# A change to a kernel

A Trainium2 kernel in Tile for eight cores. Each change is traced through the code before it is run; then its result is given, and at the end why.

## The inputs

From the reference program:

~~~python
kernel_name = 'mk_xattn_ffn_d1_seqx_r4_647808'
~~~

The reference program's inputs, by name, type and shape, before any split over the cores:

~~~text
x: bfloat16 [64, 128, 256]
ctx_1024: bfloat16 [64, 128, 256]
L0_xattn_igate_w: bfloat16 [8, 768]
L0_xattn_igate_b: bfloat16 [8]
L0_xattn_fgate_w: bfloat16 [8, 768]
L0_xattn_fgate_b: bfloat16 [8]
L0_xattn_ln_scale: bfloat16 [256]
L0_ffn_w1: bfloat16 [1024, 256]
L0_ffn_conv_w: bfloat16 [1024, 1, 3]
L0_ffn_conv_b: bfloat16 [1024]
L0_ffn_w2: bfloat16 [256, 1024]
~~~

## The kernel

This version passes the check below.

~~~python
import math
import ml_dtypes
import numpy as np
from concourse import bass, mybir
from concourse.libnrt import PhysicalAddress
from concourse.replica_groups import get_dma_mask_from_physical, logical_to_physical_core_id
AX = ("core_a", "core_b", "hbm")
BF = mybir.dt.bfloat16
F32 = mybir.dt.float32
F16 = mybir.dt.float16
I16 = mybir.dt.int16
ALU = mybir.AluOpType
ACT = mybir.ActivationFunctionType
AXL = mybir.AxisListType
ET = mybir.EngineType
NB = 8
GB = 4
FB = 2
NP = NB // FB
NH = 8
DH = 32
D = 256
HID = 1024
MAGIC = 1536.0
def input_shard_spec():
    return {"x": (AX, None, None), "ctx_1024": (AX, None, None)}
def _merge(*gens):
    todo = []
    for order, chunks in enumerate(gens):
        for i, c in enumerate(chunks):
            todo.append(((i + 0.5) / len(chunks), order, c))
    for _, _, c in sorted(todo, key=lambda t: (t[0], t[1])):
        c()
def kernel(tc, ins, outs):
    nc = tc.nc
    V, S, G, T = nc.vector, nc.scalar, nc.gpsimd, nc.tensor
    x, ctx, out = ins["x"], ins["ctx_1024"], outs[0]
    bf = ml_dtypes.bfloat16
    r = np.arange(128)
    head = np.array([4 * (n % 2) + 2 * (n // 4) + (n // 2) % 2 for n in range(NH)])
    maskh = (r[:, None] % 8 == head[None, :]).astype(np.float32)
    negm = np.where(r[:, None] <= r[None, :], 0.0, -1e30)
    cls = (r // 8) % 4
    sel = np.stack([cls == 3, cls < 2, (cls == 2) * 1.0 - (cls == 3) * 1.0, cls == 1, (cls > 1) * -1.0, (cls == 0) * 1.0 - (cls == 1) * 1.0], 1)
    c_all = nc.inline_tensor(np.concatenate([
        np.concatenate([np.eye(128), maskh, negm], 1).astype(bf),
        np.concatenate([np.eye(128), sel], 1).astype(np.float32).view(bf),
        np.eye(128).astype(np.float16).view(bf)], 1))
    cpool = tc.tile_pool(name="const", bufs=1)
    wpool = tc.tile_pool(name="work", bufs=2)
    ppool = tc.tile_pool(name="psum", bufs=2, space=bass.MemoryType.PSUM)
    dpool = tc.tile_pool(name="dram", bufs=1, space=bass.MemoryType.DRAM)
    with cpool as cp, wpool as wp, ppool as pp, dpool as dp:
        def aux(shape, dt, name):
            return pp.tile(shape, dt, name=name, tag="aux", bufs=2)
        cst = cp.tile([128, 660], BF, name="cst")
        idb, mskh, neg = cst[:, 0:128], cst[:, 128:136], cst[:, 136:264]
        cft = cst[:, 264:532].bitcast(F32)
        idh = cst[:, 532:660].bitcast(F16)
        idf = cft[:, 0:128]
        alp, bet, gam, alp2, bet2, gam2 = (cft[:, 128 + i:129 + i] for i in range(6))
        xa = [cp.tile([128, n, D], BF, name=f"xa{i}") for i, n in enumerate((FB, FB, 2 * FB))]
        ca = [cp.tile([128, n, D], BF, name=f"ca{i}") for i, n in enumerate((FB, FB, 2 * FB))]
        xs = [xa[0][:], xa[1][:], xa[2][:, 0:FB], xa[2][:, FB:2 * FB]]
        cx = [ca[0][:], ca[1][:], ca[2][:, 0:FB], ca[2][:, FB:2 * FB]]
        xr = x[:, :, :].rearrange("b p d -> p b d")
        cr = ctx[:, :, :].rearrange("b p d -> p b d")
        wgr = cp.tile([64, 768], BF, name="wgr")
        gbr = cp.tile([128, 2], BF, name="gbr")
        w1s = cp.tile([128, 8, D], BF, name="w1s")
        w2s = cp.tile([128, 2, HID], BF, name="w2s")
        cbb = cp.tile([128, 8], BF, name="cbb")
        lnb = cp.tile([128, D], BF, name="lnb")
        cwd = dp.tile([3, HID], BF, name="cwd")
        cwb = cp.tile([128, 3, HID], BF, name="cwb")
        ld = nc.sync.dma_start
        def load(i, lo, hi):
            ld(out=xa[i][:], in_=xr[:, lo:hi])
            ld(out=ca[i][:], in_=cr[:, lo:hi])
        load(0, 0, FB)
        ld(out=cst[:], in_=c_all[:, :])
        for i, nm in enumerate(("igate", "fgate")):
            src = ins[f"L0_xattn_{nm}_w"][:, :].unsqueeze(0).to_broadcast([4, 8, 768])
            ld(out=wgr[32 * i:32 * i + 32, :], in_=src)
        load(1, FB, 2 * FB)
        for i, nm in enumerate(("igate", "fgate")):
            src = ins[f"L0_xattn_{nm}_b"][:].rearrange("(o n u) -> o n u", o=1, u=1).to_broadcast([16, 8, 1])
            ld(out=gbr[:, i:i + 1], in_=src)
        ld(out=w1s[:], in_=ins["L0_ffn_w1"][:, :].rearrange("(m p) d -> p m d", p=128))
        ld(out=cwd[:], in_=ins["L0_ffn_conv_w"][:, :, :].rearrange("h o j -> (o j) h"))
        load(2, 2 * FB, 4 * FB)
        ld(out=lnb[:], in_=ins["L0_xattn_ln_scale"][:].rearrange("(o n) -> o n", o=1).to_broadcast([128, D]))
        ld(out=cwb[:].rearrange("p j h -> p (j h)"), in_=cwd[:].rearrange("j h -> (j h)").rearrange("(o n) -> o n", o=1).to_broadcast([128, 3 * HID]))
        ld(out=cbb[:], in_=ins["L0_ffn_conv_b"][:].rearrange("(m p) -> p m", p=128))
        ld(out=w2s[:], in_=ins["L0_ffn_w2"][:, :].rearrange("(m p) d -> p m d", p=128))
        S.preload_act_table_set("natural_log_exp_and_others")
        ones = cp.tile([128, 128], BF, name="ones")
        G.memset(ones[:], 1.0)
        onesf = cp.tile([128, 128], F32, name="onesf")
        G.memset(onesf[:], 1.0)
        mhalf = cp.tile([128, 2], F32, name="mhalf")
        G.memset(mhalf[:], -0.5)
        lnc = cp.tile([128, 1], F32, name="lnc")
        G.memset(lnc[:], 0.5 * math.log(DH))
        epsc = cp.tile([128, 1], F32, name="epsc")
        G.memset(epsc[:], 1e-5)
        mag = cp.tile([128, 1], F32, name="mag")
        G.memset(mag[:], -MAGIC)
        vaug = [cp.tile([128, FB, NH, DH + 2], BF, name=f"vaug{g}") for g in range(NP)]
        for t in vaug:
            G.memset(t[:, :, :, DH:DH + 1], 1.0)
            G.memset(t[:, :, :, DH + 1:DH + 2], -1.0)
        xqTs = [cp.tile([128, 2, FB, 130], BF, name=f"xqT{g}") for g in range(2)]
        for t in xqTs:
            G.memset(t[:, :, :, 0:1], 0.0)
            G.memset(t[:, :, :, 129:130], 0.0)
        cbf = cp.tile([128, 8], F32, name="cbf")
        wg = cp.tile([128, 6, 64], BF, name="wg")
        gbf = cp.tile([128, 2], F32, name="gbf")
        def gate_weights():
            pw = aux([128, 6, 64], BF, "pw")
            for k in range(6):
                T.transpose(pw[:, k], wgr[:, k * 128:(k + 1) * 128], idb[0:64, 0:64])
            S.copy(wg[:], pw[:])
        qT = [cp.tile([128, FB, 2, 128], BF, name=f"qT{g}") for g in range(NP)]
        kT = [cp.tile([128, FB, 2, 128], BF, name=f"kT{g}") for g in range(NP)]
        lnq = {}
        def ln1(g):
            h = {}
            def ctxt():
                pt = pp.tile([128, FB, 2, 128], BF, name="pt", tag="mm")
                for f in range(FB):
                    for k in range(2):
                        T.transpose(pt[:, f, k], cx[g][:, f, k * 128:(k + 1) * 128], idb)
                S.copy(kT[g][:], pt[:])
            def stats():
                mv = wp.tile([128, FB, 2], F32, name="mv1")
                st = wp.tile([128, FB, 6], F32, name="st1")
                for f in range(FB):
                    V.bn_stats(st[:, f], xs[g][:, f])
                for f in range(FB):
                    V.bn_aggr(mv[:, f], st[:, f])
                rs = wp.tile([128, FB], F32, name="rs1")
                if g < 2:
                    S.activation(rs[:], mv[:, :, 1], ACT.Ln, bias=epsc[:])
                    S.activation(rs[:], rs[:], ACT.Exp, scale=-0.5)
                else:
                    G.tensor_scalar(rs[:], mv[:, :, 1], 1e-5, 0.0, op0=ALU.add, op1=ALU.add)
                    G.tensor_tensor(rs[:], rs[:], mhalf[:], op=ALU.pow)
                h["mv"], h["rs"] = mv, rs
            def apply():
                q = wp.tile([128, FB, D], BF, name="q")
                for f in range(FB):
                    V.tensor_scalar(q[:, f], xs[g][:, f], h["mv"][:, f, 0:1], h["rs"][:, f:f + 1], op0=ALU.subtract, op1=ALU.mult)
                h["q"] = q
            def trans():
                q = h["q"]
                pt = pp.tile([128, FB, 2, 128], BF, name="pt", tag="mm")
                for f in range(FB):
                    for k in range(2):
                        T.transpose(pt[:, f, k], q[:, f, k * 128:(k + 1) * 128], idb)
                S.copy(qT[g][:], pt[:])
            def va():
                G.tensor_copy(vaug[g][:, :, :, 0:DH], cx[g].rearrange("p f (h e) -> p f h e", h=NH))
            return [ctxt, stats, apply, trans, va]
        Dm = [cp.tile([128, 2, 2, FB, 256], BF, name=f"Dm{g}") for g in range(NP)]
        en = [cp.tile([128, GB, NH], F32, name=f"en{g}") for g in range(2)]
        def gates(g):
            h = {}
            def c0():
                if g == 0:
                    V.tensor_copy(gbf[:], gbr[:])
                pz = aux([128, 2, 128], F32, "pz")
                for ty in (1, 0):
                    for k in range(6):
                        for bb in range(GB):
                            T.matmul(pz[32 * bb:32 * bb + 32, ty], lhsT=wg[:, k, 32 * ty:32 * ty + 32], rhs=(qT if k < 2 else kT)[g * 2 + bb // FB][:, bb % FB, k % 2], start=(k == 0), stop=(k == 5))
                ab = wp.tile([128, 128], F32, name="ab")
                S.activation(ab[:], pz[:, 1], ACT.Abs, bias=gbf[:, 1:2])
                S.activation(ab[:], ab[:], ACT.Exp, scale=-1.0)
                S.activation(ab[:], ab[:], ACT.Ln, bias=1.0)
                z0 = wp.tile([128, 128], F32, name="z0")
                V.tensor_scalar(z0[:], pz[:, 1], gbf[:, 1:2], 0.0, op0=ALU.add, op1=ALU.min)
                h.update(pz=pz, ab=ab, z0=z0)
            def c0b():
                pz, ab, z0 = h["pz"], h["ab"], h["z0"]
                cs = wp.tile([128, 128], F32, name="cs")
                V.tensor_tensor_scan(cs[:], z0[:], ab[:], 0.0, op0=ALU.add, op1=ALU.subtract)
                a = wp.tile([128, 128], F32, name="a")
                V.scalar_tensor_tensor(a[:], pz[:, 0], gbf[:, 0:1], cs[:], op0=ALU.add, op1=ALU.subtract)
                h.update(cs=cs, a=a)
            def c1():
                cs, a = h["cs"], h["a"]
                Mt = wp.tile([128, 128], F32, name="Mt")
                V.tensor_tensor_scan(Mt[:], a[:], a[:], -3.0e38, op0=ALU.max, op1=ALU.max)
                at = wp.tile([128, 128], F32, name="at")
                S.activation(at[:], a[:], ACT.Identity, scale=alp2, bias=bet2)
                mt = wp.tile([128, 128], F32, name="mt")
                S.activation(mt[:], Mt[:], ACT.Identity, scale=alp, bias=bet)
                Mh = wp.tile([128, 128], BF, name="Mh")
                V.tensor_copy(Mh[:], Mt[:])
                ah = wp.tile([128, 128], BF, name="ah")
                V.tensor_copy(ah[:], a[:])
                Rb = wp.tile([128, 1, 128], BF, name="Rb")
                V.scalar_tensor_tensor(Rb[:, 0], Mh[:], gam, mt[:], op0=ALU.mult, op1=ALU.add)
                Rms = []
                for hf in range(2):
                    Rm = wp.tile([128, NH // 2, 128], BF, name=f"Rm{hf}")
                    V.tensor_tensor(Rm[:], Rb[:].to_broadcast([128, 4, 128]), mskh[:, 4 * hf:4 * hf + 4].unsqueeze(2).to_broadcast([128, 4, 128]), op=ALU.mult)
                    Rms.append(Rm)
                Lb = wp.tile([128, 128], BF, name="Lb")
                V.scalar_tensor_tensor(Lb[:], ah[:], gam2, at[:], op0=ALU.mult, op1=ALU.add)
                V.tensor_tensor(cs[:], cs[:], Mt[:], op=ALU.add)
                h.update(Rm=Rms, Lb=Lb)
            def c3():
                pm = aux([128, GB, NH], F32, "pm")
                T.matmul(pm[:], lhsT=h["cs"][:], rhs=idf.rearrange("p (b c h) -> p b c h", b=GB, c=4)[:, :, 0], start=True, stop=True)
                S.activation(en[g][:], pm[:], ACT.Exp, scale=-1.0, bias=lnc[:])
                G.tensor_scalar(en[g][:], en[g][:], 1e-6 * math.sqrt(DH), 0.0, op0=ALU.add, op1=ALU.add)
            def dm(u, hf):
                def run():
                    for f in range(FB):
                        pd = pp.tile([128, 512], F32, name="pd", tag="mm")
                        p0 = 32 * (2 * u + f)
                        T.matmul(pd[:], lhsT=idb, rhs=neg.unsqueeze(1).to_broadcast([128, 4, 128]), start=True, stop=False)
                        T.matmul(pd[:], lhsT=h["Lb"][p0:p0 + 32], rhs=h["Rm"][hf][p0:p0 + 32], start=False, stop=True)
                        S.activation(Dm[g * 2 + u][:, hf, :, f], pd[:].rearrange("p (i s) -> p i s", i=2), ACT.Exp)
                return run
            return [c0, c0b, c1, dm(0, 0), dm(0, 1), c3, dm(1, 0), dm(1, 1)]
        mw, wts = {}, {}
        W1 = cp.tile([128, 2, 3, HID], BF, name="W1")
        W2 = cp.tile([128, 8, D], BF, name="W2")
        def wmean(nm, w, u):
            def run():
                if u == 0:
                    mw[nm] = cp.tile([128, 2], F32, name=f"sa{nm}")
                junk = wp.tile([128, 1024], BF, name="junk", bufs=1)
                S.activation(junk[:], w[:].rearrange("p m d -> p (m d)")[:, 1024 * u:1024 * u + 1024], ACT.Abs, accum_out=mw[nm][:, u:u + 1])
            return run
        def wscale(nm):
            def run():
                sa = mw[nm]
                ps = aux([128, 1], F32, "ps")
                for u in range(2):
                    T.matmul(ps[:], lhsT=onesf[:], rhs=sa[:, u:u + 1], start=(u == 0), stop=(u == 1))
                m_ = cp.tile([128, 1], F32, name=f"mw{nm}")
                V.tensor_scalar(m_[:], ps[:], 1.0 / (HID * D), 1e-5, op0=ALU.mult, op1=ALU.max)
                mr = cp.tile([128, 1], F32, name=f"mr{nm}")
                V.reciprocal(mr[:], m_[:])
                mw[nm] = (m_, mr)
            return run
        def wtern(nm, w):
            def run():
                wt = cp.tile([128, 2048], F16, name=f"wt{nm}")
                V.tensor_scalar(wt[:], w[:].rearrange("p m d -> p (m d)"), mw[nm][1][:], MAGIC, op0=ALU.mult, op1=ALU.add)
                V.tensor_scalar(wt[:], wt[:], MAGIC - 1.0, MAGIC + 1.0, op0=ALU.max, op1=ALU.min)
                wts[nm] = wt
            return run
        w1T = cp.tile([128, 2, HID], BF, name="w1T")
        def w1trans(k):
            def run():
                wt = wts["1"][:].rearrange("p (m d) -> p m d", m=8)
                pt = pp.tile([128, 8, 128], F16, name="ptw", tag="mm")
                for m in range(8):
                    T.transpose(pt[:, m], wt[:, m, k * 128:(k + 1) * 128], idh)
                S.activation(w1T[:, k], pt[:].rearrange("p m h -> p (m h)"), ACT.Identity, bias=mag[:])
            return run
        def w1fold(k, j):
            def run():
                eng = G if j == 2 else V
                eng.tensor_tensor(W1[:, k, j], w1T[:, k], cwb[:, j], op=ALU.mult)
            return run
        def w2trans(half):
            def run():
                wt = wts["2"][:].rearrange("p (m d) -> p m d", m=2)
                pt = pp.tile([128, 4, 2, 128], F16, name="ptv", tag="mm")
                for kk in range(4):
                    k = half * 4 + kk
                    for m in range(2):
                        T.transpose(pt[:, kk, m], wt[:, m, k * 128:(k + 1) * 128], idh)
                S.activation(W2[:, half * 4:(half + 1) * 4], pt[:].rearrange("p k m d -> p k (m d)"), ACT.Identity, bias=mag[:])
            return run
        ys = [cp.tile([128, FB, D], BF, name=f"ys{g}") for g in range(NP)]
        x2s, mxs = {}, {}
        def attn(g, fast=False):
            h = {}
            def qkm(hf):
                def run():
                    pq = pp.tile([128, 2, FB, 2, 128], F32, name="pq", tag="qk")
                    for f in range(FB):
                        for j in range(2):
                            for i2 in range(2):
                                p0 = 32 * (2 * hf + i2)
                                T.matmul(pq[:, i2, f, j], lhsT=kT[g][p0:p0 + 32, f, j], rhs=qT[g][p0:p0 + 32, f, j], start=True, stop=True)
                    h[hf] = pq
                return run
            def cm(hf):
                def run():
                    if hf == 0:
                        h["C"] = wp.tile([128, 2, 2, FB, 256], BF, name="C")
                    V.tensor_tensor(h["C"][:, hf].rearrange("p i f s -> p i (f s)"), h[hf][:].rearrange("p i f j s -> p i (f j s)"), Dm[g][:, hf].rearrange("p i f s -> p i (f s)"), op=ALU.mult)
                return run
            def num(f):
                def run():
                    pn = aux([128, NH, DH + 2], F32, "pn")
                    for n in range(NH):
                        i, j = n % 4, n // 4
                        T.matmul(pn[:, n], lhsT=h["C"][:, i // 2, i % 2, f, j * 128:(j + 1) * 128], rhs=vaug[g][:, f, n], start=True, stop=True)
                    h["pn", f] = pn
                return run
            def norm():
                b = g * FB
                eps = 1e-6 * math.sqrt(DH)
                den = wp.tile([128, FB, NH, 1], F32, name="den")
                hS = wp.tile([128, FB, NH, DH], F32, name="hS")
                h["hS"] = hS
                for sg in range(2):
                    for f in range(FB):
                        other = en[b // GB][:, b % GB + f] if sg == 0 else den[:, f, :, 0]
                        V.scalar_tensor_tensor(den[:, f, :, 0], h["pn", f][:, :, DH + sg], eps, other, op0=ALU.add, op1=ALU.max)
                V.reciprocal(den[:], den[:])
                if fast:
                    for f in range(FB):
                        V.tensor_tensor(hS[:, f], h["pn", f][:, :, 0:DH], den[:, f].to_broadcast([128, NH, DH]), op=ALU.mult)
                    return
                sh = wp.tile([128, 2, FB], F32, name="sh")
                h["sh"] = sh
                junk = wp.tile([128, D], BF, name="junk2")
                for f in range(FB):
                    V.tensor_tensor_reduce(hS[:, f], h["pn", f][:, :, 0:DH], den[:, f].to_broadcast([128, NH, DH]), 1.0, 0.0, ALU.mult, ALU.add, sh[:, 0, f:f + 1])
                    S.activation(junk[:], hS[:, f].rearrange("p h e -> p (h e)"), ACT.Square, accum_out=sh[:, 1, f:f + 1])
            def stat():
                h["r"], h["nmr"] = moments(h["sh"], True)
            def apply():
                t = wp.tile([128, FB, D], F32, name="t1")
                for f in range(FB):
                    S.activation(t[:, f], h["hS"][:, f].rearrange("p h e -> p (h e)"), ACT.Identity, scale=h["r"][:, f:f + 1], bias=h["nmr"][:, f:f + 1])
                    G.tensor_tensor(t[:, f], t[:, f], lnb[:], op=ALU.mult)
                h["t"] = t
            def resid():
                x2 = wp.tile([128, FB, D], F32, name="x2", bufs=4)
                mx = wp.tile([128, 2, FB], F32, name="mx")
                junk = wp.tile([128, D], BF, name="junk2")
                for f in range(FB):
                    V.tensor_tensor_reduce(x2[:, f], h["t"][:, f], xs[g][:, f], 1.0, 0.0, ALU.add, ALU.add, mx[:, 0, f:f + 1])
                    S.activation(junk[:], x2[:, f], ACT.Square, accum_out=mx[:, 1, f:f + 1])
                x2s[g], mxs[g] = x2, mx
            def fstat():
                h["mv"], h["r"] = bn_moments([h["hS"][:, f].rearrange("p h e -> p (h e)") for f in range(FB)])
            def fapply():
                t = wp.tile([128, FB, D], F32, name="t1")
                for f in range(FB):
                    V.scalar_tensor_tensor(t[:, f], h["hS"][:, f].rearrange("p h e -> p (h e)"), h["mv"][:, f, 0:1], lnb[:], op0=ALU.subtract, op1=ALU.mult)
                h["t"] = t
            def fresid():
                x2 = wp.tile([128, FB, D], F32, name="x2", bufs=4)
                for f in range(FB):
                    V.scalar_tensor_tensor(x2[:, f], h["t"][:, f], h["r"][:, f:f + 1], xs[g][:, f], op0=ALU.mult, op1=ALU.add)
                x2s[g] = x2
            head = [qkm(0), cm(0), qkm(1), cm(1), num(0), num(1), norm]
            return head + ([fstat, fapply, fresid] if fast else [stat, apply, resid])
        def bn_moments(rows):
            mv = wp.tile([128, FB, 2], F32, name="mv2")
            rr = wp.tile([128, FB], F32, name="rr2")
            st = wp.tile([128, FB, 6], F32, name="st2")
            for f in range(FB):
                V.bn_stats(st[:, f], rows[f])
            for f in range(FB):
                V.bn_aggr(mv[:, f], st[:, f])
            S.activation(rr[:], mv[:, :, 1], ACT.Ln, bias=epsc[:])
            S.activation(rr[:], rr[:], ACT.Exp, scale=-0.5)
            return mv, rr
        def moments(s, full):
            nm = wp.tile([128, FB], F32, name="nm_")
            v = wp.tile([128, FB], F32, name="v_")
            q = wp.tile([128, FB], F32, name="q_")
            V.tensor_scalar(nm[:], s[:, 0], -1.0 / D, 0.0, op0=ALU.mult, op1=ALU.add)
            V.tensor_scalar(v[:], s[:, 1], 1.0 / D, 1e-5, op0=ALU.mult, op1=ALU.add)
            V.tensor_tensor(q[:], nm[:], nm[:], op=ALU.mult)
            V.tensor_tensor(v[:], v[:], q[:], op=ALU.subtract)
            rr = wp.tile([128, FB], F32, name="r_")
            G.tensor_tensor(rr[:], v[:], mhalf[:], op=ALU.pow)
            if full:
                V.tensor_tensor(nm[:], nm[:], rr[:], op=ALU.mult)
            return rr, nm
        def quant(g, fast=False):
            h = {}
            def c0():
                c = wp.tile([128, FB, D], F32, name="c")
                h["am"] = wp.tile([128, FB], F32, name="amx")
                if fast:
                    mv, h["r"] = bn_moments([x2s[g][:, f] for f in range(FB)])
                    for f in range(FB):
                        V.tensor_scalar(c[:, f], x2s[g][:, f], mv[:, f, 0:1], None, op0=ALU.subtract)
                else:
                    h["r"], nm = moments(mxs[g], False)
                    for f in range(FB):
                        S.activation(c[:, f], x2s[g][:, f], ACT.Identity, bias=nm[:, f:f + 1])
                V.tensor_reduce(h["am"][:], c[:], axis=AXL.X, op=ALU.max, apply_absolute_value=True)
                h["c"] = c
            def c1():
                rr = h["r"]
                d = wp.tile([128, 3, FB], F32, name="d_")
                V.tensor_tensor(d[:, 0], h["am"][:], rr[:], op=ALU.mult)
                V.tensor_scalar(d[:, 0], d[:, 0], 1e-5, 1.0 / 127.0, op0=ALU.max, op1=ALU.mult)
                V.reciprocal(d[:, 1], d[:, 0])
                V.tensor_tensor(d[:, 1], d[:, 1], rr[:], op=ALU.mult)
                V.tensor_scalar(d[:, 2], d[:, 0], mw["1"][0][:], None, op0=ALU.mult)
                h["d"] = d
            def c2():
                d = h["d"]
                ch = wp.tile([128, FB, D], F16, name="ch")
                xq = wp.tile([128, FB, D], BF, name="xq")
                for f in range(FB):
                    V.tensor_scalar(ch[:, f], h["c"][:, f], d[:, 1, f:f + 1], MAGIC, op0=ALU.mult, op1=ALU.add)
                    (V if fast else G).tensor_scalar(xq[:, f], ch[:, f], -MAGIC, d[:, 2, f:f + 1], op0=ALU.add, op1=ALU.mult)
                h["xq"] = xq
            def c3():
                pt = aux([128, 2, FB, 128], BF, "ptq")
                for f in range(FB):
                    for k in range(2):
                        T.transpose(pt[:, k, f], h["xq"][:, f, k * 128:(k + 1) * 128], idb)
                S.copy(xqTs[g % 2][:, :, :, 1:129], pt[:])
            return [c0, c1, c2, c3]
        hss, bufd = {}, {}
        def ffn1(g, fs=(0, 1)):
            lo, hi = fs[0], fs[-1] + 1
            n = (hi - lo) * 128
            def tile(m):
                def run():
                    if m == 0 and lo == 0:
                        hss[g] = wp.tile([128, 8, FB * 128], BF, name="hs")
                    ph = pp.tile([128, n], F32, name="ph", tag="mm")
                    i = 0
                    for j in range(3):
                        for k in range(2):
                            T.matmul(ph[:], lhsT=W1[:, k, j, m * 128:(m + 1) * 128], rhs=xqTs[g % 2][:, k, lo:hi, j:j + 128], start=(i == 0), stop=(i == 5))
                            i += 1
                    S.activation(hss[g][:, m, lo * 128:hi * 128], ph[:], ACT.Silu, bias=cbf[:, m:m + 1])
                return run
            return [tile(m) for m in range(8)]
        def ffn2(g, fs=(0, 1)):
            h = {}
            lo, nf = fs[0], len(fs)
            n = nf * 128
            tail = nf == 1
            def buf(name, k, dt, bufs):
                if lo == 0:
                    bufd[name] = wp.tile([128, k, FB * 128], dt, name=name, bufs=bufs)
                return bufd[name][:, :, lo * 128:lo * 128 + n]
            def c0():
                hs = hss[g][:, :, lo * 128:lo * 128 + n]
                ha = buf("ha", 8, I16, 1)
                for u in range(2):
                    V.tensor_scalar(ha[:, 4 * u:4 * u + 4], hs[:, 4 * u:4 * u + 4].bitcast(I16), 0x7FFF, None, op0=ALU.bitwise_and)
                h["hb"] = ha.bitcast(BF)
            def c1():
                hb = h["hb"]
                f1 = buf("f1", 4, BF, 1)
                V.tensor_tensor(f1, hb[:, 0:4], hb[:, 4:8], op=ALU.max)
                V.tensor_tensor(f1[:, 0:2], f1[:, 0:2], f1[:, 2:4], op=ALU.max)
                f3 = wp.tile([128, nf, 128], BF, name=f"f3{n}")
                V.tensor_tensor(f3[:].rearrange("p f t -> p (f t)"), f1[:, 0], f1[:, 1], op=ALU.max)
                pf = aux([128, nf, 128], BF, "pf")
                for f in range(nf):
                    T.transpose(pf[:, f], f3[:, f], idb)
                h["pf"] = pf
            def c2():
                am = wp.tile([128, nf], F32, name=f"am2{n}")
                V.tensor_reduce(am[:], h["pf"][:], axis=AXL.X, op=ALU.max)
                V.tensor_scalar(am[:], am[:], 1e-5, 1.0 / 127.0, op0=ALU.max, op1=ALU.mult)
                sb = wp.tile([128, nf, 1], BF, name=f"sb{n}")
                with nc.allow_low_precision(reason="bf16 quantisation scale, the same one dequantises"):
                    V.reciprocal(sb[:, :, 0], am[:])
                dg = wp.tile([128, nf, 128], BF, name=f"dg{n}")
                (V if tail else G).tensor_tensor(dg[:], idb.unsqueeze(1).to_broadcast([128, nf, 128]), sb[:].to_broadcast([128, nf, 128]), op=ALU.mult)
                iv = wp.tile([128, nf], F32, name=f"iv{n}")
                V.reciprocal(iv[:], sb[:, :, 0])
                V.tensor_scalar(iv[:], iv[:], mw["2"][0][:], None, op0=ALU.mult)
                pb = aux([128, n], F32, "pb")
                T.matmul(pb[:], lhsT=ones[:], rhs=dg[:].rearrange("p f t -> p (f t)"), start=True, stop=True)
                sbc = wp.tile([128, 1, n], BF, name=f"sbc{n}")
                S.copy(sbc[:, 0], pb[:])
                h.update(iv=iv, sbc=sbc)
            def c3():
                hi = buf("hi", 8, I16, 1)
                hq = buf("hq", 8, BF, 2)
                for u in range(2):
                    sl = slice(4 * u, 4 * u + 4)
                    V.tensor_tensor(hi[:, sl], hss[g][:, sl, lo * 128:lo * 128 + n], h["sbc"][:].to_broadcast([128, 4, n]), op=ALU.mult)
                    if tail:
                        V.tensor_copy(hq[:, sl], hi[:, sl])
                    elif u == 0:
                        G.tensor_copy(hq[:, sl], hi[:, sl])
                    else:
                        S.copy(hq[:, sl], hi[:, sl])
                h["hq"] = hq
            def mm2(f):
                def run():
                    py = aux([128, D], F32, "py")
                    for k in range(8):
                        kk = k if tail else (k + 4) % 8
                        T.matmul(py[:], lhsT=h["hq"][:, kk, f * 128:(f + 1) * 128], rhs=W2[:, kk], start=(k == 0), stop=(k == 7))
                    if tail:
                        V.scalar_tensor_tensor(ys[g][:, lo + f], py[:], h["iv"][:, f:f + 1], x2s[g][:, lo + f], op0=ALU.mult, op1=ALU.add)
                    else:
                        yt = wp.tile([128, D], F32, name="yt")
                        S.activation(yt[:], py[:], ACT.Copy, scale=h["iv"][:, f:f + 1])
                        G.tensor_tensor(ys[g][:, f], yt[:], x2s[g][:, f], op=ALU.add)
                    if f == nf - 1:
                        b0 = g * FB + lo
                        nc.sync.dma_start(out=out[b0:b0 + nf].rearrange("b p d -> p b d"), in_=ys[g][:, lo:lo + nf])
                return run
            return [c0, c1, c2, c3] + [mm2(f) for f in range(nf)]
        pieces = [(0, 0, 2), (1, 0, 2), (2, 0, 2), (3, 0, 1), (3, 1, 2)]
        every = [cp.tile([128, 8, hi - lo, D], BF, name=f"every{g}{lo}") for g, lo, hi in pieces]
        with tc.collective(replica_groups=[list(range(8))], shared_outs=[e[:] for e in every], sems=len(pieces)) as cc:
            def gather(i):
                def run():
                    g, lo, hi = pieces[i]
                    for arm in tc.SwitchCoreId([ET.Pool, ET.SP], n=128):
                        rank = arm.logical % 8
                        root = logical_to_physical_core_id(arm.logical - rank, arm.node_id_4)
                        if rank == 0:
                            if i == 0:
                                cc.wait_entry_barrier(synchronizes=[e[:] for e in every])
                            n = sum(bin(get_dma_mask_from_physical(logical_to_physical_core_id(arm.logical + s, arm.node_id_4), root)).count("1") for s in range(1, 8))
                            cc.wait_inc(cc.sems[i], n, acquire=[every[i][:]])
                            for s in range(1, 8):
                                b0 = s * NB + g * FB
                                nc.sync.dma_start(out=out[b0 + lo:b0 + hi].rearrange("b p d -> p b d"), in_=every[i][:, s])
                        else:
                            pa = PhysicalAddress.from_phys(root, node_id=arm.node_id_4)
                            mask = get_dma_mask_from_physical(arm.pa.phys, root)
                            cc.remote_dma(every[i][:, rank], ys[g][:, lo:hi], remote_sem=cc.sems[i], pid=pa.pnc, routing_id=pa.rid, dma_engine_mask=mask)
                return run
            L, G0, G1 = [ln1(g) for g in range(NP)], gates(0), gates(1)
            A0, Q0 = attn(0, True), quant(0, True)
            w1f = [w1fold(k, j) for j in range(3) for k in range(2)]
            with tc.manual_schedule():
                for c in (L[0][0], gate_weights, L[0][1], L[0][2], L[1][0], L[0][3], L[1][1], L[1][2], L[1][3], L[0][4], L[1][4],
                          G0[0], wmean("1", w1s, 0), G0[1], G0[2], L[2][0], L[3][0], L[2][1], L[3][1],
                          G0[3], A0[0], G0[4], A0[2], wmean("1", w1s, 1), G0[5], A0[1], A0[3], L[2][2], L[3][2], wscale("1"),
                          L[2][3], L[3][3], A0[4], A0[5], wtern("1", w1s), A0[6], w1trans(0), w1trans(1), A0[7], G1[0],
                          A0[8], L[2][4], w1f[4], G1[1], A0[9], G1[2], Q0[0], w1f[0], Q0[1], w1f[1], Q0[2], w1f[5], L[3][4], Q0[3],
                          w1f[2], w1f[3], G0[6], G0[7], G1[3], G1[4], G1[5], G1[6], G1[7]):
                    c()
                V.tensor_copy(cbf[:], cbb[:])
            _merge([wmean("2", w2s, 0), wmean("2", w2s, 1), wscale("2"), wtern("2", w2s), w2trans(0), w2trans(1)], attn(1))
            _merge(ffn1(0), quant(1), attn(2))
            _merge(ffn1(1), ffn2(0) + [gather(0)], quant(2), attn(3))
            _merge(ffn1(2), ffn2(1) + [gather(1)], quant(3))
            _merge(ffn1(3, (0,)) + ffn1(3, (1,)), ffn2(2) + [gather(2)])
            _merge(ffn2(3, (0,)) + [gather(3)])
            _merge(ffn2(3, (1,)) + [gather(4)])
~~~

## The check

Each version is built for the chip and then run in the instruction-level simulator with its race detector on. The run must end, and the outputs must be finite and agree with the reference within bounds. A version can fail by a data race, a semaphore race, a deadlock, NaN or inf, wrong values, a read of memory that it has not written, or a refusal by the build. The simulator fills memory that was never written with NaN and refuses most reads of bytes that still belong to an earlier tile. Tile gives a tile its slot at its first write; tiles of one tag take their slots in the order in which the code first writes them, while other ready work may be reordered; a deadlock over slots is found when the kernel is built.

## Change 1, to the kernel above

~~~diff
--- before.py
+++ after.py
@@ -222,9 +222,9 @@
                     for f in range(FB):
                         pd = pp.tile([128, 512], F32, name="pd", tag="mm")
                         p0 = 32 * (2 * u + f)
-                        T.matmul(pd[:], lhsT=idb, rhs=neg.unsqueeze(1).to_broadcast([128, 4, 128]), start=True, stop=False)
-                        T.matmul(pd[:], lhsT=h["Lb"][p0:p0 + 32], rhs=h["Rm"][hf][p0:p0 + 32], start=False, stop=True)
+                        T.matmul(pd[:], lhsT=h["Lb"][p0:p0 + 32], rhs=h["Rm"][hf][p0:p0 + 32], start=True, stop=True)
                         S.activation(Dm[g * 2 + u][:, hf, :, f], pd[:].rearrange("p (i s) -> p i s", i=2), ACT.Exp)
+                    G.affine_select(out=Dm[g * 2 + u][:, hf], in_=Dm[g * 2 + u][:, hf], pattern=[[0, 8], [1, 128]], compare_op=ALU.is_ge, fill=0.0, base=0, channel_multiplier=-1)
                 return run
             return [c0, c0b, c1, dm(0, 0), dm(0, 1), c3, dm(1, 0), dm(1, 1)]
         mw, wts = {}, {}
~~~

### Trace

1. The diff has one hunk, inside `dm(u, hf)`.
   - The two-matmul group on `pd` (tag "mm", [128, 512] F32, one 2 KiB bank) loses its first member, the `idb` × `neg` product. The remaining matmul becomes `start=True, stop=True`.
   - After the `f` loop, a GpSimd `affine_select` rewrites `Dm[g * 2 + u][:, hf]` in place, with fill 0.0. No semaphore, tag or tile shape changes.

2. Accumulation group. The surviving matmul `lhsT=h["Lb"][p0:p0 + 32]`, `rhs=h["Rm"][hf][p0:p0 + 32]` writes 128 partitions × 4·128 = 512 columns. Could anything in `pd` be left unwritten or added to stale data? By the Trainium skill's page on PSUM, a first matmul clears the written bits of its bank and quadrants and overwrites. It covers all 512 columns, so the `Exp` reads only fresh values.

3. Row tiles. With u=0 the operands start at partitions 0 and 32; with u=1, at 64 and 96. Could matmuls of two row tiles now meet in one bank, since no full-height matmul sits between them? Each `f` takes a new `pd`, and two live tiles do not share a bank. The "mm" tag has two slots, so a slot's next writer follows the release of its old tile, after the `S.activation` read. This closes.

4. Orientation of the mask. `neg` came from `np.where(r[:, None] <= r[None, :], 0.0, -1e30)`, and with `lhsT=idb` the sum received neg[p, t]: kept where p ≤ t. The new predicate is 0 + (-1)·p + 0·i8 + 1·t ≥ 0, so t ≥ p is kept. At p=0 all 128 columns stay; at p=64, t=64..127; at p=127 only t=127. The diagonal stays in both forms.

5. Index walk. `Dm` is [128, 2, 2, FB, 256], so the `[:, hf]` slice is [128, 2, 2, 256], 1024 contiguous elements a partition. The pattern [[0,8],[1,128]] also counts 1024. The activation splits 512 columns as i=2 by s=256, with s = j·128 + t; element (i, f, j, t) has flat index ((i·2+f)·2+j)·128+t. The inner pattern index is therefore t for every head and batch, the last element 1023 giving t=127. Both `f` writes precede the select, so it sees the whole half.

6. Legality and memory. GpSimd has no PSUM access, but input and output are SBUF, BF16 and the same addresses. No storage is added. The pattern has two free dimensions against three in the operand slice; the slice is contiguous and counts agree. The Trainium skill does not say more on this instruction.

7. Ordering. `Dm` is written by ScalarE, rewritten by GpSimd and read by VectorE in `cm`. In the schedule `G0[3]` and `G0[4]` come before `A0[1]` and `A0[3]`; `G0[6]` and `G0[7]` precede `attn(1)`; `G1[3], G1[4], G1[6], G1[7]` precede `attn(2)` and `attn(3)`. Tile derives the dependencies from these accesses. Could the GpSimd queue close a cycle? Each select waits only on activations written earlier, and the next GpSimd work, such as `G.tensor_scalar(en[g][:], ...)` in `c3`, feeds nothing those activations need. No cycle forms.

8. Range of the exponent. For kept elements a[s] − M[t] ≤ 0, apart from rounding. For s > t it was pushed to −1e30; now `Exp` sees a[s] − M[t] itself. Can it overflow? `cs` accumulates the log-sigmoid of the forget gate, and a subtracts it. A gate near zero loses 0.693 a step, 88.0 over 127 steps, at the edge of the float32 limit near 88.7. A gate bias of 3 loses about 0.05, or 6.2 in all, which is harmless. The bias and weights come from `ins`, with values left out.

9. Effect of an overflow. The fill is a selection, not a multiplication by zero, so an inf above the threshold would be replaced before `cm` multiplies it with `pq`; no inf times zero follows. The intermediate `Dm` would still hold inf, which would count on the way. The lines show the overflow as possible with weak forget gates, not as certain.

10. Weighing. Mask, coverage, ordering and slots close. The riskiest access is the in-place rewrite of `Dm[g * 2 + u][:, hf]`, closed by its tracked dependency between `S.activation` and `cm`. The residual risk is an unmasked exponent overflowing for unprinted gate biases. The forecast is a pass, with inf on the way as the main alternative.

Verdict before the run: it passes the check (chance of passing: 62 in 100).

### Result

The version produced NaN or inf.

~~~text
concourse.bass_interp.WorkerFailure: Worker process crashed during simulation: 1 (exit code 1), 2 (exit code 1), 3 (exit code 1), 4 (exit code 1), 5 (exit code 1), 6 (exit code 1), 7 (exit code 1), 8 (exit code 1)
Worker 1 raised bass_rust.NonfiniteError: dt.float32@pd_373_set:[[512, 128], [1, 512]]_acted has 22 nonfinite elements, 0.0335693359375%
(The other workers' errors are in this exception's `raised`, and on stderr.)
~~~

## Trying a fix

Step 8 already found this fault. The 22 nonfinite elements, of 128 × 512, are in the `Exp` result taken from `pd`: with the `neg` product gone, a[s] − M[t] for s > t overflows before `affine_select` runs. The exponent needs a ceiling ahead of `S.activation`.

~~~diff
--- before.py
+++ after.py
@@ -224,4 +224,5 @@
                         p0 = 32 * (2 * u + f)
                         T.matmul(pd[:], lhsT=h["Lb"][p0:p0 + 32], rhs=h["Rm"][hf][p0:p0 + 32], start=True, stop=True)
+                        V.tensor_scalar(pd[:], pd[:], 0.0, None, op0=ALU.min)
                         S.activation(Dm[g * 2 + u][:, hf, :, f], pd[:].rearrange("p (i s) -> p i s", i=2), ACT.Exp)
                     G.affine_select(out=Dm[g * 2 + u][:, hf], in_=Dm[g * 2 + u][:, hf], pattern=[[0, 8], [1, 128]], compare_op=ALU.is_ge, fill=0.0, base=0, channel_multiplier=-1)
~~~

Every kept exponent is at most 0 apart from rounding, so `ALU.min` with 0.0 leaves its value and bounds each masked `Exp` by 1, which the select then zeroes. The clamp rewrites `pd` in place as F32, adds no tile, and its dependencies follow code order. The remaining risk is a second fault hidden behind the first, most likely in the select's two-dimension pattern over a slice with three free dimensions. Chance of passing: 84 in 100.

The patched version passed the check.

The run confirms that bounding the exponent ahead of `Exp` is enough and that the select's pattern fits the slice; the patched version was not run on a chip. The patch cures the fault: no masked exponent stays positive. It keeps the change and adds a VectorE pass over each `pd`. "leaves its value" holds only up to rounding: a kept exponent that rounding made positive becomes 0.

## Why change 1 failed

The rule, which comes from the message, is that the simulator stops at a nonfinite activation result; by the code's order nothing masks it earlier. Before the change, the matmul with `neg` put −1e30 on the masked elements, so their exp was 0.

On a chip (not run) only the checker objects: as written, `affine_select` replaces every s > t element with `fill=0.0` before `cm` reads `Dm`.

The trace in hindsight. Step 10 went wrong. It ranked "an unmasked exponent overflowing for unprinted gate biases" as a residual risk, although step 8 had already found the spot and the number, 88.0 against 88.7.

Step 8 left out the input gate. `V.scalar_tensor_tensor(a[:], pz[:, 0], gbf[:, 0:1], cs[:], op0=ALU.add, op1=ALU.subtract)` adds its logit, so with a neutral forget gate a spread of about 0.7 between two positions closes the gap. It then set against that a bias of 3, which nothing printed supports.

Step 9 rightly said that inf in the intermediate "would count on the way", yet step 10 gave it little weight. What step 10 closed, mask, coverage, ordering and slots, held in the patched version.

To carry over. When a causal mask moves from before an `Exp` to after it, bound the exponent on the masked side over the full sequence, adding every term of it, because the simulator rejects inf even where a later select would discard it.
